# A change to a kernel

A Trainium2 kernel in raw Bass. Each change is traced through the code before it is run; then its result is given, and at the end why.

## The inputs

The reference program's inputs, by name, type and shape:

~~~text
x: float32 [12500, 256]
src: int32 [200000]
dst: int32 [200000]
edge_attr_96: float32 [200000, 96]
L0_gnn_u: float32 [8, 64]
L0_gnn_W1: float32 [608, 1024]
L0_gnn_b1: float32 [1024]
L0_gnn_W2: float32 [1024, 256]
L0_gnn_b2: float32 [256]
L1_gnn_W1: float32 [256, 256]
L1_gnn_att_src1: float32 [4, 64]
L1_gnn_att_dst1: float32 [4, 64]
L1_gnn_b1: float32 [256]
L1_gnn_W2: float32 [256, 256]
L1_gnn_att_src2: float32 [1, 256]
L1_gnn_att_dst2: float32 [1, 256]
L1_gnn_b2: float32 [256]
~~~

## The kernel

This version passes the check below. Parts that the changes do not touch are left out, as marked.

~~~python
import numpy as np
from contextlib import ExitStack, contextmanager
import concourse.bass as bass
from concourse import mybir
F32 = mybir.dt.float32
BF16 = mybir.dt.bfloat16
I32 = mybir.dt.int32
ALU = mybir.AluOpType
ACT = mybir.ActivationFunctionType
AX = mybir.AxisListType
P = 128
XF = 256
EF = 96
BIG = 1e30
LN_EPS = 1e-5
PAD_NODE = 1 << 20
GROUP = 23
TAPER = (12, 6, 5)
SLOTS = 3
PARTS = 4
PD = XF // PARTS
ROW = XF + 8
class Shapes:
    def __init__(self, nodes, edges):
        self.N, self.E = nodes, edges
        self.NT = -(-nodes // (14 * P)) * 14
        self.NP = self.NT * P
        self.ET = -(-edges // (32 * P)) * 32
        self.EP = self.ET * P
# ... lines 30 to 44 stand in the diff
    def sem(name):
        used.append(nc.alloc_semaphore(f"{tag}_{name}"))
        return used[-1]
    with ExitStack() as c:
        yield c, sem
    nc.clear_and_free_semaphores(used)
    nc.all_engine_barrier()
class Chain:
    def __init__(self, eng, sem):
        self.eng, self.sem, self.n = eng, sem, 0
    def mark(self, ins):
        ins.then_inc(self.sem, 1)
        self.n += 1
        return self.n
    def wait(self):
        self.eng.wait_ge(self.sem, self.n)
    def __call__(self, ins):
        self.mark(ins)
        self.wait()
def attention(nc, s, layer, H, keep, dr, io):
    EA = s.EA
    W = XF + 2 * H
    V = XF + H
    D = XF // H
    HP = H * P
    groups = s.groups
    last = groups[-1]
    table, rows_out, first = dr[f"table{layer}"], dr[f"sums{layer}"], dr[f"first{layer}"]
    with stage(nc, f"attention{layer}") as (c, sem):
        sb = lambda n, sh, dt=F32: c.enter_context(nc.sbuf_tensor(f"{n}{layer}", sh, dt))
        pb = lambda n, size=512: c.enter_context(nc.psum_tensor(f"{n}{layer}", [P, size], F32))
        rows = sb("rows_", [P, SLOTS, GROUP, ROW])
        ad = sb("ad_", [P, EA, H])
        own = sb("own_", [P, ROW])
        z = sb("z_", [P, GROUP, H])
        GH = GROUP * H
        zf = sb("zf_", [P, GH + H])
        carried_w = sb("carried_w_", [P, H])
        totals = sb("totals_", [P, PARTS, PD * (1 + GROUP)])
        mask = sb("mask_", [P, 2, PD * (1 + GROUP)])
        diag = sb("diag_", [P, H, P])
        flows = sb("flows_", [P, H, P])
        flowsT = sb("flowsT_", [P, H, P])
        top = sb("top_", [P, H])
        new = sb("new_", [P, H])
        old = sb("old_", [P, H])
        fix = sb("fix_", [P, ROW])
        turned = [pb(f"turned{i}_", 3 * 512) for i in range(2)]
        pB, pT = pb("pB_"), pb("pT_")
        pO = turned[0][:, 0:512]
        leaky = pB[:, 0:GROUP * H].rearrange("p (k h) -> p k h", h=H)
        fw = pB[:, P:P + H * GROUP].rearrange("p (h k) -> p h k", h=H)
        zm, fa = zf[:, 0:GH].rearrange("p (k h) -> p k h", h=H), zf[:, GH:GH + H]
        weights, fade = pT[:, 0:GH].rearrange("p (k h) -> p k h", h=H), pT[:, GH:GH + H]
        spare = rows[:, SLOTS - 1, :, :].rearrange("p k w -> p (k w)")
# ... lines 100 to 106 stand in the diff
        vec, zf_ready, w_ready = sem("vec_"), sem("zf_ready"), sem("w_ready")
        masked, summed, rowed = sem("masked"), sem("summed"), sem("rowed")
        tops_ready, tops_spread, fix_in, exponents, flows_ready = (sem(n) for n in ("tops_ready", "tops_spread", "fix_in", "exponents", "flows_ready"))
        flows_turned, flows_copied, carried, vec_t, fixed = (sem(n) for n in ("flows_turned", "flows_copied", "carried", "vec_t", "fixed"))
        block = c.enter_context(nc.Block())
        runs = lambda view: view.rearrange("(p e) -> p e", p=P)
        laid = lambda flat, size: flat[:, 0:PD * (1 + size)].rearrange("p (d k) -> p d k", k=1 + size)
        outv = rows_out.rearrange("(p e) f -> p (e f)", p=P)
        @block.sync
        def _(sp):
            if layer == 1:
                sp.dma_start(nat, runs(io["dst"][0:s.EAP])).then_inc(nat_in, 16)
                sp.dma_start(nat_prev, runs(io["dst_prev"][0:s.EAP])).then_inc(nat_in, 16)
            sp.wait_ge(keep["first_out"], 16 * s.NT * layer)
            sp.dma_start(ad[:, :, :].rearrange("p e h -> p (e h)"),
                         first[0:s.EAP, :].rearrange("(p e) h -> p (e h)", p=P)).then_inc(first_in, 16)
# ... lines 123 to 129 stand in the diff
                                 in_offset=bass.IndirectOffsetOnAxis(ap=keep["dst0"][:, 0:1], axis=0)).then_inc(own_in, 16)
# ... lines 131 to 147 stand in the diff
            p.indirect_dma_start(out=rows_out, out_offset=bass.IndirectOffsetOnAxis(ap=keep["head"][:, 0:1], axis=0),
                                 in_=fix[:, :], in_offset=None).then_inc(keep["sums_out"], 16)
        @block.tensor
        def _(pe):
            if layer == 1:
                pe.wait_ge(ends_ready, 1)
                pe.matmul(pB[:, 0:P], keep["ones"][:, :], diag[:, 0, :], start=True, stop=True).then_inc(ends_spread, 1)
            pe.wait_ge(tops_ready, 1)
            pe.matmul(pB[:, 0:HP], keep["ones"][:, :], diag[:, :, :].rearrange("p h q -> p (h q)"),
                      start=True, stop=True).then_inc(tops_spread, 1)
            pe.wait_ge(flows_ready, 2)
            for h in range(H):
                mm = pe.transpose(pT[:, h * P:(h + 1) * P], flows[:, h, :], keep["ident"][:, :])
# ... lines 161 to 167 stand in the diff
                mm = pe.matmul(pO[:, XF + h:XF + h + 1], flowsT[:, h, :], ends[:, XF + h:XF + h + 1], start=True, stop=True,
                               skip_group_check=True)
            mm.then_inc(carried, 1)
        @block.scalar
        def _(a):
            def spread_mask(g):
                if g.n > 1:
                    a.wait_ge(summed, PARTS * (g.n - 1))
                held = keep["same"][:, g.first:g.end].unsqueeze(1).to_broadcast([P, PD, g.size])
                a.activation(laid(mask[:, g.n % 2, :], g.size)[:, :, 1:], held, ACT.Copy).then_inc(masked, 1)
            if layer == 1:
                a.wait_ge(prepared, 1)
            spread_mask(groups[0])
            for g in groups:
                a.wait_ge(zf_ready, g.n + 1)
                both = GH + H if g.n else GH
                a.activation(pT[:, 0:both], zf[:, 0:both], ACT.Exp).then_inc(w_ready, 1)
                if g is not last:
# ... lines 186 to 192 stand in the diff
            a.wait_ge(exponents, 2)
            a.activation(flows[:, :, :], flows[:, :, :], ACT.Exp).then_inc(flows_ready, 1)
            a.activation(old[:, :], old[:, :], ACT.Exp).then_inc(flows_ready, 1)
            a.wait_ge(flows_turned, 1)
            a.activation(flowsT[:, :, :].rearrange("p h q -> p (h q)"), pT[:, 0:HP], ACT.Copy).then_inc(flows_copied, 1)
        @block.vector
        def _(v):
            link = Chain(v, vec)
            def prepare():
                chain = Chain(v, ready)
                same, off = keep["same"], keep["off"]
                v.wait_ge(nat_in, 32)
                chain(v.tensor_tensor(same[:, :], nat, nat_prev, ALU.is_equal))
                chain(v.tensor_copy(small[:, 0:1], nat[:, EA - 1:EA]))
                chain(v.tensor_scalar(diag[:, 0, :], keep["ident"][:, :], small[:, 0:1], None, ALU.mult))
                v.sem_inc(ends_ready, 1)
                chain(v.tensor_tensor_scan(lead[:, 1:EA], same[:, 1:EA], same[:, 1:EA], 1.0, ALU.mult, ALU.min))
                chain(v.tensor_reduce(small[:, 1:2], lead[:, 1:EA], AX.X, ALU.add))
                chain(v.scalar_tensor_tensor(out=keep["head"][:, :], in0=keep["pidx"][:, :], scalar=float(EA), in1=small[:, 1:2],
                                             op0=ALU.mult, op1=ALU.add))
                chain(v.memset(same[:, 0:1], 0.0))
                chain(v.tensor_scalar(off[:, 0:EA], same[:, :], -1.0, BIG, ALU.add, ALU.mult))
                chain(v.memset(off[:, EA:EA + 1], -BIG))
                chain(v.tensor_scalar(lower, keep["iota"][:, :], keep["pidx"][:, :], None, ALU.is_lt))
                chain(v.tensor_copy(small[:, 2:3], nat[:, 0:1]))
                v.wait_ge(ends_spread, 1)
                chain(v.scalar_tensor_tensor(out=keep["flow"][:, :], in0=pB[:, 0:P], scalar=small[:, 2:3], in1=lower,
                                             op0=ALU.is_equal, op1=ALU.mult))
                chain(v.tensor_scalar(keep["flow"][:, :], keep["flow"][:, :], -1.0, BIG, ALU.add, ALU.mult))
                v.sem_inc(prepared, 1)
            def destination_scores():
                v.wait_ge(first_in, 16)
                v.wait_ge(own_in, 16)
                link(v.tensor_copy(ad[:, 0, :], own[:, V:W]))
# ... lines 227 to 240 stand in the diff
                for h in range(H):
                    start = before(g)[:, V + h:V + h + 1] if g.n else -BIG
                    ins = v.tensor_tensor_scan(fw[:, h, 0:n], off[:, g.first:g.end], leaky[:, 0:n, h], start, ALU.add, ALU.max)
                link(ins)
                for h in range(H):
                    ins = v.tensor_tensor_scan(here[:, ::-1, V + h], off[:, g.first + 1:g.end + 1][:, ::-1],
                                               fw[:, h, 0:n][:, ::-1], -BIG, ALU.add, ALU.max)
                link(ins)
                ins = v.tensor_tensor(zm[:, 0:n, :], leaky[:, 0:n, :], here[:, :, V:W], ALU.subtract)
                if g.n:
                    ins = v.scalar_tensor_tensor(out=fa, in0=before(g)[:, V:W], scalar=off[:, g.first:g.first + 1],
                                                 in1=here[:, 0, V:W], op0=ALU.add, op1=ALU.subtract)
                ins.then_inc(zf_ready, 1)
            def carry_weights(g):
                v.wait_ge(w_ready, g.n + 1)
# ... lines 256 to 262 stand in the diff
                    start = carried_w[:, h:h + 1] if g.n else 0.0
                    v.tensor_tensor_scan(here[:, :, XF + h], keep["same"][:, g.first:g.end], weights[:, 0:g.size, h],
                                         start, ALU.mult, ALU.add)
            def turn(g, q):
                h = q * H // PARTS
                into = laid(turned[q % 2], g.size)
                if g.n:
                    size = groups[g.n - 1].size
# ... lines 271 to 277 stand in the diff
                if not q:
                    v.wait_ge(masked, g.n + 1)
                if g.n and q % 2 == 0:
                    v.wait_ge(rowed, 2 * (g.n - 1) + q // 2 + 1)
                n = PD * (1 + g.size)
                v.tensor_tensor_scan(totals[:, q, 0:n], mask[:, g.n % 2, 0:n], turned[q % 2][:, 0:n], 0.0,
                                     ALU.mult, ALU.add).then_inc(summed, 1)
            def running_sums(g):
                carried_at = carry_weights(g)
                first = turn(g, 0)
                sum_weights(g, carried_at)
                second = turn(g, 1)
                add_up(g, 0, first)
                add_up(g, 1, second)
                v.wait_ge(summed, PARTS * g.n + 1)
                third = turn(g, 2)
                v.wait_ge(summed, PARTS * g.n + 2)
                fourth = turn(g, 3)
                add_up(g, 2, third)
                add_up(g, 3, fourth)
            if layer == 1:
                prepare()
            for i in range(2):
                v.memset(laid(mask[:, i, :], GROUP)[:, :, 0], 0.0)
            destination_scores()
            for g in groups:
                maxima(g)
# ... lines 305 to 311 stand in the diff
                                 keep["flow"][:, :].unsqueeze(1).to_broadcast([P, H, P]), ALU.add))
            done(v.tensor_reduce(top[:, :], flows[:, :, :], AX.X, ALU.max))
            v.wait_ge(fix_in, 16)
            done(v.tensor_tensor(new[:, :], fix[:, V:W], top[:, :], ALU.max))
            v.tensor_tensor(flows[:, :, :], flows[:, :, :], new[:, :].unsqueeze(2).to_broadcast([P, H, P]),
                            ALU.subtract).then_inc(exponents, 1)
            v.tensor_tensor(old[:, :], fix[:, V:W], new[:, :], ALU.subtract).then_inc(exponents, 1)
            v.wait_ge(exponents, 2)
            done(v.tensor_copy(fix[:, V:W], new[:, :]))
            v.wait_ge(flows_ready, 2)
            done(v.tensor_tensor(fix[:, 0:XF].rearrange("p (h d) -> p h d", h=H), fix[:, 0:XF].rearrange("p (h d) -> p h d", h=H),
                                 old[:, :].unsqueeze(2).to_broadcast([P, H, D]), ALU.mult))
            done(v.tensor_tensor(fix[:, XF:V], fix[:, XF:V], old[:, :], ALU.mult))
            v.wait_ge(carried, 1)
            v.tensor_tensor(fix[:, 0:V], fix[:, 0:V], pO[:, 0:V], ALU.add).then_inc(fixed, 1)
            v.wait_ge(fixed, 1)
class At:
    def __init__(self, turn, k, per=2):
        self.turn, self.k, self.per = turn, k, per
        self.n = turn * per + k
        self.par = k % 2
        self.slot = k % per
        self.half = turn + k // per
    def plus(self, d):
        return At(self.turn, self.k + d, self.per)
def steps(eng, first, loop_first, loop_end, end, step, per=2):
    for n in range(first, loop_first):
        step(At(0, n, per), n)
    turns = max(0, (loop_end - loop_first) // per)
    if turns:
        with eng.Fori(0, turns) as turn:
            for k in range(per):
                step(At(turn, loop_first + k, per), None)
    for n in range(loop_first + per * turns, end):
        step(At(0, n, per), n)
def edge_chains(nc, s, io, dr, keep):
    NT, NP, ET = s.NT, s.NP, s.ET
    JB = 14
    NBL = NT // JB
    COUNTS = 3
    EW = s.EP // P
    G = next(g for g in range(16, 0, -1) if EW % g == 0)
    GB = G // 2
    BW = EW // 2
    BLOCKS = s.EP // 2
    NS = s.NT // 2
    HID = io["w1"].shape[1]
    HC = HID // P
    GF = io["u"].shape[1]
    N2 = 2 * P
    XB = 3
    NG = EW // G
    BUFS = 3
    with stage(nc, "edge_chains") as (c, sem):
        sb = lambda n, sh, dt=F32: c.enter_context(nc.sbuf_tensor(n, sh, dt))
        last_all = sb("last_all", [P, ET])
        ea = sb("ea", [P, BUFS, G, EF])
        duo = sb("duo", [P, 2, 2, GB, EF])
        run = sb("run", [P, BUFS, GB, 2, EF])
        begin = sb("begin_e", [P, 2, EF])
        last_run = sb("last_run", [P, 2, EF])
        nat = sb("nat", [P, EW], I32)
        nat_prev = sb("nat_prev", [P, EW], I32)
        same = sb("same_e", [P, EW])
        joins = sb("joins", [P, BW])
        parts_off = sb("parts_off", [P, BW])
        cut = sb("cut_e", [P, 2])
        count_i = sb("count_i", [P, EW], I32)
        place = last_all[:, 0:EW]
        first_i = sb("first_i", [P, 1], I32)
        dummy_i = sb("dummy_i", [P, 1], I32)
        head = sb("head", [P, 1])
        none = sb("none_e", [P, 1])
        head_i = sb("head_i", [P, 1], I32)
        first_f = sb("first_f", [P, NT])
        half_i = sb("half_i", [P, 2, NT], I32)
        half = sb("half", [P, 2, NT])
        filled = sb("filled_e", [P, NT])
        at_row = sb("at_row", [P, NT])
        whole = sb("whole", [P, 2])
# ... lines 392 to 421 left out
        rows = sb("dst_rows", [P, 2, JB, P], I32)
# ... lines 423 to 448 left out
        stored = [sem(f"run_stored{i}") for i in range(BUFS)]
# ... lines 450 to 463 left out
        runv = dr["rows"][0:BLOCKS, :].rearrange("(p b) f -> p b f", p=P)
# ... lines 465 to 478 left out
        def _(sp):
# ... lines 480 to 494 left out
            for q in range(2):
                sp.dma_start(dr["rows"][BLOCKS + q * P:BLOCKS + (q + 1) * P, :],
                             begin[:, :, :].rearrange("p m f -> p (m f)")).then_inc(blank_out, 16)
            for g in range(NG):
                if g == NG - 1:
                    sp.wait_ge(chained, 2 * GB * g + GB)
                    sp.dma_start(runv[:, g * GB:g * GB + GB // 2, :], run[:, g % BUFS, 0:GB // 2, :, :]
                                 .rearrange("p b m f -> p b (m f)")).then_inc(stored[g % BUFS], 16)
                    sp.wait_ge(chained, 2 * GB * (g + 1))
                    sp.dma_start(runv[:, g * GB + GB // 2:(g + 1) * GB, :], run[:, g % BUFS, GB // 2:GB, :, :]
                                 .rearrange("p b m f -> p b (m f)")).then_inc(stored[g % BUFS], 16)
# ... lines 506 to 510 left out
                sp.dma_start(runv[:, g * GB:(g + 1) * GB, :],
                             run[:, g % BUFS, :, :, :].rearrange("p b m f -> p b (m f)")).then_inc(stored[g % BUFS], 16)
# ... lines 513 to 519 left out
            for i in range(BUFS):
                sp.wait_ge(stored[i], 16 * len(range(i, NG, BUFS)) + 16 * (i == LAST))
            sp.wait_ge(blank_out, 32)
        @block.scalar
        def _(a):
# ... lines 525 to 570 left out
            for i, (c0, w) in enumerate(SPREADS):
# ... lines 572 to 595 left out
        def _(g):
# ... lines 597 to 608 left out
            for b in range(NBL):
# ... lines 610 to 612 left out
                for q in range(JB):
                    g.indirect_dma_start(
                        out=rows[:, b % 2, q, :], out_offset=None, in_=tiles_of("dst"),
# ... lines 616 to 620 left out
            for i in range(BUFS):
                g.wait_ge(stored[i], 16 * len(range(i, NG, BUFS)) + 16 * (i == LAST))
            g.indirect_dma_start(out=fix[:, :, :].rearrange("p m f -> p (m f)"), out_offset=None, in_=dr["rows"],
                                 in_offset=bass.IndirectOffsetOnAxis(ap=head_i[:, 0:1], axis=0)).then_inc(fix_in, 16)
            g.wait_ge(fixed, 2)
            g.indirect_dma_start(out=dr["rows"], out_offset=bass.IndirectOffsetOnAxis(ap=head_i[:, 0:1], axis=0),
                                 in_=fix[:, :, :].rearrange("p m f -> p (m f)"), in_offset=None).then_inc(keep["fix_out"], 16)
        @block.tensor
        def _(pe):
# ... lines 630 to 636 left out
            for i, (c0, w) in enumerate(SPREADS):
# ... lines 638 to 687 left out
        def _(v):
# ... lines 689 to 715 left out
            def whole_tiles(b):
                js = slice(b * JB, (b + 1) * JB)
                v.wait_ge(counted_act, JB * (b + 1))
                v.tensor_scalar(full_i[:, js], signs[:, js], 0.5, ET / 2, ALU.mult, ALU.add).then_inc(full_ready, 1)
            def edges_of_tile(b):
                js = slice(b * JB, (b + 1) * JB)
                v.wait_ge(rows_in[b % 2], 16 * JB * (b // 2 + 1))
                v.tensor_tensor(le[:, :, :], rows[:, b % 2, :, :], node[:, js].unsqueeze(2).to_broadcast([P, JB, P]),
# ... lines 724 to 727 left out
            def ends():
# ... lines 729 to 746 left out
            def blocks_of_nodes():
# ... lines 748 to 768 left out
                done(v.tensor_tensor(lone[:, 0:2, :], lone[:, 0:2, :], filled[:, :].unsqueeze(1).to_broadcast([P, 2, NT]),
                                     ALU.mult))
                done(v.tensor_scalar(lone[:, 2:4, :], lone[:, 0:2, :], -1.0, BIG, ALU.add, ALU.mult))
            def heads_of_runs():
                link = Chain(v, headed)
                v.wait_ge(counted, 3)
                link(v.scalar_tensor_tensor(out=place[:, 1:EW], in0=same[:, 1:EW], scalar=float(EW), in1=count_i[:, 1:EW],
                                            op0=ALU.mult, op1=ALU.add))
                link(v.memset(place[:, 0:1], float(EW)))
                link(v.tensor_reduce(head[:, :], place[:, :], AX.X, ALU.min))
                link(v.tensor_scalar(whole[:, 0:1], head[:, :], float(EW), None, ALU.is_ge))
                link(v.tensor_scalar(head_i[:, :], head[:, :], float(EW), None, ALU.min))
                link(v.tensor_scalar(head_i[:, :], head_i[:, :], 1, None, ALU.arith_shift_right))
                link(v.tensor_copy(head[:, :], head_i[:, :]))
                link(v.scalar_tensor_tensor(out=none[:, :], in0=head[:, :], scalar=0.0, in1=dummy_i[:, :],
                                            op0=ALU.is_equal, op1=ALU.mult))
                link(v.tensor_tensor(head[:, :], head[:, :], first_i[:, :], ALU.add))
                link(v.tensor_tensor(head[:, :], head[:, :], none[:, :], ALU.max))
                link(v.tensor_copy(head_i[:, :], head[:, :]))
                v.sem_inc(heads, 1)
                link(v.tensor_tensor(whole[:, 0:1], whole[:, 0:1], same[:, 0:1], ALU.mult))
                link(v.tensor_scalar(whole[:, 1:2], whole[:, 0:1], -1.0, BIG, ALU.add, ALU.mult))
                for m in range(2):
                    link(v.tensor_copy(wide[:, m, :], whole[:, m:m + 1].to_broadcast([P, EF])))
                v.sem_inc(heads, 1)
            def between(g):
# ... lines 795 to 798 left out
                if g == END_AT:
                    ends()
# ... lines 801 to 810 left out
            def pairs_of_edges(g):
# ... lines 812 to 814 left out
                for m, op in enumerate((ALU.add, ALU.max)):
# ... lines 816 to 818 left out
            for e in range(BW):
# ... lines 820 to 827 left out
                if k == 0:
                    v.wait_ge(paired, 2 * (g + 1))
                    if g >= BUFS:
                        v.wait_ge(stored[g % BUFS], 16 * (g // BUFS))
                if k == GB - 1 and g + 1 < NG:
                    pairs_of_edges(g + 1)
                for m, (by, op0, op1) in enumerate(((joins, ALU.mult, ALU.add), (parts_off, ALU.add, ALU.max))):
# ... lines 835 to 837 left out
                    v.scalar_tensor_tensor(out=run[:, g % BUFS, k, m, :], in0=before, scalar=by[:, e:e + 1],
# ... lines 839 to 872 left out
def node_mlp(nc, s, io, dr, keep):
# ... lines 874 to 876 left out
    H = 4
# ... lines 878 to 880 left out
    R = 3 * EF - 2 * P
    EA = s.EA
    BACK = 6
    with stage(nc, "node_mlp") as (c, sem):
# ... lines 885 to 920 left out
        zeros = sb("zeros", [P, EA])
# ... lines 922 to 958 left out
        def _(sp):
# ... lines 960 to 981 left out
            sp.dma_start(b2[:, :], io["b2"].unsqueeze(0).to_broadcast([P, XF])).then_inc(b2_in, 16)
# ... lines 983 to 988 left out
            for h in range(H):
                sp.dma_start(first1[:, h * EA:(h + 1) * EA], zeros[:, :]).then_inc(zeros_out, 16)
# ... lines 991 to 1000 left out
        def _(g):
            def lone_edges(n):
                for t in range(2):
                    for i in range(2):
                        g.indirect_dma_start(
                            out=lone_ea[:, n % 2, t, i, :], out_offset=None, in_=io["ea"],
                            in_offset=bass.IndirectOffsetOnAxis(ap=keep["gather"][:, 1 + i, 2 * n + t:2 * n + t + 1], axis=0),
                        ).then_inc(agg_in[n % 2], 16)
            def last_pairs(n):
                for t in range(2):
                    g.indirect_dma_start(
                        out=agg[:, n % 2, t, :], out_offset=None, in_=dr["rows"],
                        in_offset=bass.IndirectOffsetOnAxis(ap=keep["gather"][:, 0, 2 * n + t:2 * n + t + 1], axis=0),
                    ).then_inc(agg_in[n % 2], 16)
            def scores_to_edges(n):
                for j in range(2 * n, 2 * n + 2):
                    g.wait_ge(ald_ready, j + 1)
                    g.indirect_dma_start(
                        out=dr["first1"], out_offset=bass.IndirectOffsetOnAxis(ap=keep["first"][:, j:j + 1], axis=0),
# ... lines 1020 to 1036 left out
        def _(pe):
            pe.wait_ge(w1_in, 16 * 5)
            def products(at, kk):
                for h in range(2):
                    cols = slice((2 * kk + h) * P, (2 * kk + h + 1) * P)
# ... lines 1042 to 1045 left out
            def step(at, n):
                nxt, prev = at.plus(1), at.plus(-1)
                mlp = n is None or 0 <= n < NS
                if mlp:
                    pe.wait_ge(t_copied, at.n + 2)
                    pe.wait_ge(m1_added, at.n * KK + 2)
                    for h in range(2):
                        for kk in range(KK):
                            rows = slice(kk * R, (kk + 1) * R)
                            pe.matmul(pM1[kk][:, h * N2:(h + 1) * N2], w1r[rows, h, :], fT[rows, at.par, 2, :],
# ... lines 1056 to 1103 left out
        def _(a):
# ... lines 1105 to 1131 left out
            for m, name in enumerate(("g1_src", "g1_dst")):
                a.dma_start(att[:, m, :], io[name].rearrange("h d -> (h d)").unsqueeze(0)
                            .to_broadcast([P, XF])).then_inc(wg_in, 16)
            a.dma_start(g2b[:, :], io["g2_b"].unsqueeze(0).to_broadcast([P, XF])).then_inc(g2b_in, 16)
            a.dma_start(g1b[:, 0:XF], io["g1_b"].unsqueeze(0).to_broadcast([P, XF])).then_inc(g1b_in, 16)
            a.dma_start(wg2[:, :, 0:XF], io["g2_w"].rearrange("(k p) n -> p k n", p=P)).then_inc(late_in, 16)
            for m, name in enumerate(("g2_src", "g2_dst")):
                a.dma_start(att2[:, m, :], io[name].rearrange("h d -> (h d)").unsqueeze(0)
                            .to_broadcast([P, XF])).then_inc(late_in, 16)
            all_steps(a, step)
        @block.vector
        def _(v):
# ... lines 1144 to 1149 left out
            def statistics(at, w, src):
# ... lines 1151 to 1158 left out
                v.tensor_scalar(var[:, w, :].unsqueeze(2), mv[:, w, :, 1:2], LN_EPS, None, ALU.add).then_inc(var_ready[w], 1)
            def inverse(at, w):
# ... lines 1161 to 1163 left out
                v.scalar_tensor_tensor(out=nb[:, w, :].unsqueeze(2), in0=mv[:, w, :, 0:1], scalar=-1.0,
                                       in1=rstd[:, w, :].unsqueeze(2), op0=ALU.mult, op1=ALU.mult).then_inc(nb_ready[w], 1)
# ... lines 1166 to 1171 left out
            def biased(at, n):
# ... lines 1173 to 1176 left out
                v.tensor_tensor(x1b[:, at.par, :, :], x1[:, at.par, :, :],
                                g2b[:, :].unsqueeze(1).to_broadcast([P, 2, XF]), ALU.add).then_inc(x1b_ready, 1)
            def joined_edges(at, n):
# ... lines 1180 to 1184 left out
                for t in range(2):
                    for m, (op0, op1) in enumerate(kinds):
# ... lines 1187 to 1189 left out
                for t in range(2):
                    for m, (op0, op1) in enumerate(kinds):
# ... lines 1192 to 1195 left out
            def features(at):
                v.wait_ge(mids, at.n * 8 + 8)
                for t in range(2):
# ... lines 1199 to 1204 left out
                    ins = v.tensor_scalar(feat[:, at.par, t, 2 * P:3 * P].rearrange("p (g r) -> p g r", g=4),
                                          whole[:, 0, EF - R:EF].unsqueeze(1).to_broadcast([P, 4, R]),
                                          inv[:, bass.ds(j, 1)], None, ALU.mult)
                ins.then_inc(feat_ready, 1)
# ... lines 1209 to 1214 left out
            def residual(at):
# ... lines 1216 to 1218 left out
                v.tensor_tensor(res[:, at.par, :, :], res[:, at.par, :, :],
                                b2[:, :].unsqueeze(1).to_broadcast([P, 2, XF]), ALU.add).then_inc(res_ready, 1)
# ... lines 1221 to 1290 left out
class Shares:
    def __init__(self, nc, c, sem, s, layer, H, keep, dr):
        self.s, self.H, self.keep = s, H, keep
        self.W = XF + 2 * H
        self.CH = 2 * PER
        self.rows = dr[f"sums{layer}"]
        sb = lambda n, sh: c.enter_context(nc.sbuf_tensor(f"{n}_c{layer}", sh, F32))
        self.acc = sb("acc", [P, 2, self.CH, ROW])
        self.es, self.shares = sb("es", [P, s.NT, H]), sb("shares", [P, 2, s.NT, H])
        self.none, self.top, self.den = sb("none", [P, s.NT]), sb("top", [P, self.CH, H]), sb("den", [P, self.CH, H])
        self.acc_in = [sem("acc_in0"), sem("acc_in1")]
        self.exponents, self.exps = sem("exponents"), sem("exps")
        self.layer = layer
    def gather(self, g, n):
        for u in range(2):
            j = 2 * n + u
            g.indirect_dma_start(
                out=self.acc[:, n // PER % 2, j % self.CH, :], out_offset=None, in_=self.rows,
# ... lines 1309 to 1311 left out
        s, H, keep = self.s, self.H, self.keep
# ... lines 1313 to 1316 left out
    def maxima(self, v, chain, ch):
        H, js = self.H, slice(ch * self.CH, (ch + 1) * self.CH)
        ga, gb = self.shares[:, 0, js, :], self.shares[:, 1, js, :]
        v.wait_ge(self.acc_in[ch % 2], 16 * self.CH * (ch // 2 + 1))
        chain(v.tensor_tensor(ga, self.acc[:, ch % 2, :, XF + H:self.W],
                              self.none[:, js].unsqueeze(2).to_broadcast([P, self.CH, H]), ALU.add))
# ... lines 1323 to 1329 left out
    def divide(self, v, chain, ch):
        H, js = self.H, slice(ch * self.CH, (ch + 1) * self.CH)
# ... lines 1332 to 1337 left out
        chain(v.tensor_tensor(both, both, den.rearrange("p j h -> p (j h)").unsqueeze(1).to_broadcast([P, 2, self.CH * H]), ALU.mult))
def close_first(nc, s, H, io, dr, keep):
# ... lines 1340 to 1343 left out
    BUFS = 4
    AHEAD = 10
    LATE = 3
    with stage(nc, "close_first") as (c, sem):
# ... lines 1348 to 1387 left out
        def _(g):
# ... lines 1389 to 1391 left out
            for n in range(NS + LATE):
# ... lines 1393 to 1395 left out
                if n >= LATE:
                    g.wait_ge(ald_ready, n - LATE + 1)
                    for j in (2 * (n - LATE), 2 * (n - LATE) + 1):
                        g.indirect_dma_start(
                            out=dr["first2"], out_offset=bass.IndirectOffsetOnAxis(ap=keep["first"][:, j:j + 1], axis=0),
# ... lines 1401 to 1449 left out
        def _(v):
# ... lines 1451 to 1454 left out
            for n in range(NS + 1):
                if n < NS:
# ... lines 1457 to 1460 left out
                    v.tensor_tensor(t1[:, n % 2, :, :].rearrange("p t (h d) -> p t h d", h=H),
                                    sh.acc[:, n // PER % 2, 2 * n % sh.CH:2 * n % sh.CH + 2, 0:XF].rearrange("p t (h d) -> p t h d", h=H),
                                    two(sh.shares[:, 0], n).unsqueeze(3).to_broadcast([P, 2, H, D]), ALU.mult).then_inc(summed, 1)
                    v.wait_ge(own_in[n % AHEAD], 16 * (n // AHEAD + 1))
                    v.tensor_tensor(own[:, n % 2, :, :].rearrange("p t (h d) -> p (t h) d", h=H),
                                    hrow[:, n % AHEAD, :, :].rearrange("p t (h d) -> p (t h) d", h=H),
                                    two(sh.shares[:, 1], n).rearrange("p t h -> p (t h)").unsqueeze(2)
                                    .to_broadcast([P, 2 * H, D]), ALU.mult).then_inc(own_ready, 1)
# ... lines 1469 to 1481 left out
def close_last(nc, s, H, io, dr, keep):
    NT, NS = s.NT, s.NT // 2
    BUFS = 6
# ... lines 1485 to 1562 left out
def gnn_layer_then_gat(nc, s, io):
    H1, H2 = io["g1_src"].shape[0], io["g2_src"].shape[0]
    dram = lambda n, sh, dt=F32: nc.dram_tensor(n, sh, dt).ap()
    dr = dict(rows=dram("rows_d", [s.EP // 2 + 2 * P, 2 * EF]), pre=dram("pre_d", [s.NT // 2, P, io["w1"].shape[1] // P, 2 * P]),
              x1=dram("x1_d", [s.NP, XF]), wg2=dram("wg2_d", [P, 2, XF + 2]))
    for layer, H in ((1, H1), (2, H2)):
        dr[f"table{layer}"] = dram(f"table{layer}_d", [s.NP, ROW])
        dr[f"sums{layer}"] = dram(f"sums{layer}_d", [s.EAP, ROW])
        dr[f"first{layer}"] = dram(f"first{layer}_d", [s.EAP + s.NP, H])
    with ExitStack() as c:
        sb = lambda n, sh, dt=F32: c.enter_context(nc.sbuf_tensor(n, sh, dt))
        keep = dict(ident=sb("k_ident", [P, P]), iota=sb("k_iota", [P, P], BF16), ones=sb("k_ones", [P, P]),
# ... lines 1575 to 1577 left out
                    src=sb("k_src", [P, s.EA], I32), dst0=sb("k_dst0", [P, 1], I32), head=sb("k_head", [P, 1], I32),
                    same=sb("k_same", [P, s.EA]), off=sb("k_off", [P, s.EA + 1]), flow=sb("k_flow", [P, P]))
# ... lines 1580 to 1616 left out
~~~

## The check

Each version is built for the chip and then run in the instruction-level simulator with its race detector on. The run must end, and the outputs must be finite and agree with the reference within bounds. A version can fail by a data race, a semaphore race, a deadlock, NaN or inf, wrong values, a read of memory that it has not written, or a refusal by the build. The simulator fills memory that was never written with NaN and refuses most reads of bytes that still belong to an earlier tile.

## Change 1, to the kernel above

~~~diff
--- before.py
+++ after.py
@@ -30,15 +30,21 @@
         self.EA = -(-edges // (GROUP * P)) * GROUP
         self.EAP = self.EA * P
         self.groups = []
-        for size in [GROUP] * (self.EA // GROUP - 1) + list(TAPER):
+        for size in [GROUP] * (self.EA // GROUP - 1):
             self.groups.append(Group(self.groups, size))
+        for n, size in enumerate(TAPER):
+            self.groups.append(Group(self.groups, size, sum(TAPER[:n])))
 class Group:
-    def __init__(self, earlier, size):
-        self.n, self.size = len(earlier), size
+    def __init__(self, earlier, size, at=0):
+        self.n, self.size, self.at = len(earlier), size, at
         self.first = sum(g.size for g in earlier)
         self.end = self.first + size
-        self.slot, self.use = self.n % SLOTS, self.n // SLOTS
-        self.landed = 16 * (size + sum(g.size for g in earlier if g.slot == self.slot))
+        fills = sum(not g.at for g in earlier)
+        self.slot, self.use = (fills - (at > 0)) % SLOTS, (fills - (at > 0)) // SLOTS
+        self.by = SLOTS + sum(g.at > 0 for g in earlier) if at else self.slot
+        self.landed = 16 * (size + sum(g.size for g in earlier if g.by == self.by))
+        self.rows = slice(at, at + size)
+        self.last = at + size - 1
 @contextmanager
 def stage(nc, tag):
     used = []
@@ -100,7 +106,7 @@
         nat, nat_prev = spare[:, 0:EA].bitcast(I32), spare[:, EA:2 * EA].bitcast(I32)
         lead, small = spare[:, 2 * EA:3 * EA], spare[:, 3 * EA:3 * EA + 4]
         lower = flows[:, 0, :]
-        gath_in = [sem(f"gath_in{i}") for i in range(SLOTS)]
+        gath_in = [sem(f"gath_in{i}") for i in range(SLOTS + len(TAPER) - 1)]
         stored = [sem(f"stored{i}") for i in range(SLOTS)]
         own_in, first_in, nat_in = sem("own_in"), sem("first_in"), sem("nat_in")
         ready, ends_ready, ends_spread, prepared = sem("ready"), sem("ends_ready"), sem("ends_spread"), sem("prepared")
@@ -123,7 +129,7 @@
             for g in groups:
                 sp.wait_ge(rowed, 2 * g.n + 2)
                 sp.dma_start(outv[:, g.first * ROW:g.end * ROW],
-                             rows[:, g.slot, 0:g.size, :].rearrange("p k w -> p (k w)")).then_inc(stored[g.slot], 16)
+                             rows[:, g.slot, g.rows, :].rearrange("p k w -> p (k w)")).then_inc(stored[g.slot], 16)
         @block.gpsimd
         def _(p):
             p.indirect_dma_start(out=own[:, :], out_offset=None, in_=table,
@@ -131,17 +137,17 @@
             for g in groups:
                 if layer == 1 and g.n == SLOTS - 1:
                     p.wait_ge(prepared, 1)
-                if g.use:
+                if g.use and not g.at:
                     p.wait_ge(stored[g.slot], 16 * g.use)
                     p.wait_ge(summed, PARTS * (g.n - SLOTS + 1) + 1)
                 for k in range(g.size):
                     e = g.first + k
                     p.indirect_dma_start(
-                        out=rows[:, g.slot, k, :], out_offset=None, in_=table,
+                        out=rows[:, g.slot, g.at + k, :], out_offset=None, in_=table,
                         in_offset=bass.IndirectOffsetOnAxis(ap=keep["src"][:, e:e + 1], axis=0),
-                    ).then_inc(gath_in[g.slot], 16)
+                    ).then_inc(gath_in[g.by], 16)
             for i in range(SLOTS):
-                p.wait_ge(stored[i], 16 * len(groups[i::SLOTS]))
+                p.wait_ge(stored[i], 16 * sum(g.slot == i for g in groups))
             p.indirect_dma_start(out=fix[:, :], out_offset=None, in_=rows_out,
                                  in_offset=bass.IndirectOffsetOnAxis(ap=keep["head"][:, 0:1], axis=0)).then_inc(fix_in, 16)
             p.wait_ge(fixed, 1)
@@ -161,7 +167,7 @@
             mm.then_inc(flows_turned, 1)
             pe.wait_ge(flows_copied, 1)
             pe.wait_ge(rowed, 2 * len(groups))
-            ends = rows[:, last.slot, last.size - 1, :]
+            ends = rows[:, last.slot, last.last, :]
             for h in range(H):
                 pe.matmul(pO[:, h * D:(h + 1) * D], flowsT[:, h, :], ends[:, h * D:(h + 1) * D], start=True, stop=True,
                           skip_group_check=True)
@@ -186,7 +192,7 @@
                     spread_mask(groups[g.n + 1])
                 for q in range(PARTS):
                     a.wait_ge(summed, PARTS * g.n + q + 1)
-                    ins = a.activation(rows[:, g.slot, 0:g.size, q * PD:(q + 1) * PD],
+                    ins = a.activation(rows[:, g.slot, g.rows, q * PD:(q + 1) * PD],
                                        laid(totals[:, q, :], g.size)[:, :, 1:].rearrange("p d k -> p k d"), ACT.Copy)
                     if q % 2:
                         ins.then_inc(rowed, 1)
@@ -227,14 +233,14 @@
                 for h in range(H):
                     link(v.tensor_tensor_scan(ad[:, :, h], keep["same"][:, :], ad[:, :, h], 0.0, ALU.mult, ALU.add))
             def before(g):
-                return rows[:, groups[g.n - 1].slot, groups[g.n - 1].size - 1, :]
+                return rows[:, groups[g.n - 1].slot, groups[g.n - 1].last, :]
             def maxima(g):
                 n = g.size
-                here, off = rows[:, g.slot, 0:n, :], keep["off"]
+                here, off = rows[:, g.slot, g.rows, :], keep["off"]
                 if n < GROUP:
                     v.wait_ge(summed, PARTS * (g.n - 1))
                     v.memset(laid(mask[:, g.n % 2, :], n)[:, :, 0], 0.0)
-                v.wait_ge(gath_in[g.slot], g.landed)
+                v.wait_ge(gath_in[g.by], g.landed)
                 link(v.tensor_tensor(z[:, 0:n, :], here[:, :, XF:V], ad[:, g.first:g.end, :], ALU.add))
                 link(v.scalar_tensor_tensor(out=leaky[:, 0:n, :], in0=z[:, 0:n, :], scalar=0.2, in1=z[:, 0:n, :],
                                             op0=ALU.mult, op1=ALU.max))
@@ -256,7 +262,7 @@
                 if g.n:
                     return link.mark(v.tensor_tensor(carried_w[:, :], before(g)[:, XF:V], fade, ALU.mult))
             def sum_weights(g, at):
-                here = rows[:, g.slot, 0:g.size, :]
+                here = rows[:, g.slot, g.rows, :]
                 if g.n:
                     v.wait_ge(vec, at)
                 for h in range(H):
@@ -271,7 +277,7 @@
                     v.tensor_scalar(into[:, :, 0], laid(totals[:, q, :], size)[:, :, size], fade[:, h:h + 1], None, ALU.mult)
                 else:
                     v.memset(into[:, :, 0], 0.0)
-                return link.mark(v.tensor_tensor(into[:, :, 1:].rearrange("p d k -> p k d"), rows[:, g.slot, 0:g.size, q * PD:(q + 1) * PD],
+                return link.mark(v.tensor_tensor(into[:, :, 1:].rearrange("p d k -> p k d"), rows[:, g.slot, g.rows, q * PD:(q + 1) * PD],
                                                  weights[:, 0:g.size, h:h + 1].to_broadcast([P, g.size, PD]), ALU.mult))
             def add_up(g, q, at):
                 v.wait_ge(vec, at)
@@ -305,7 +311,7 @@
                 if g is last:
                     done = Chain(v, vec_t)
                     v.tensor_tensor(diag[:, :, :], keep["ident"][:, :].unsqueeze(1).to_broadcast([P, H, P]),
-                                    rows[:, g.slot, g.size - 1, V:W].unsqueeze(2).to_broadcast([P, H, P]), ALU.mult).then_inc(tops_ready, 1)
+                                    rows[:, g.slot, g.last, V:W].unsqueeze(2).to_broadcast([P, H, P]), ALU.mult).then_inc(tops_ready, 1)
                 running_sums(g)
             v.wait_ge(tops_spread, 1)
             done(v.tensor_tensor(flows[:, :, :], pB[:, 0:HP].rearrange("p (h q) -> p h q", h=H),
~~~

### Trace

1. The hunks, in order.
- `Shapes` and `Group`: the three taper groups get `at` 0, 12 and 18. `slot`, `use`, `by`, `landed`, `rows` and `last` are computed anew.
- `gath_in`: 3 + 3 - 1 = 5 semaphores instead of 3.
- Sync: the store reads `rows[:, g.slot, g.rows, :]` and still increments `stored[g.slot]`.
- Pool: the slot wait is skipped where `g.at` is set, the gather goes to row `g.at + k` and increments `gath_in[g.by]`, and the final `stored` counts change.
- Tensor: `ends` uses `last.last`.
- Scalar: the copy to `rows` goes to `g.rows`.
- Vector: `before`, `here`, the gather wait, `turn` and the `diag` source use the new indices.

2. Constructor arithmetic. Let F = `EA // GROUP - 1` be the number of full groups; take F = 7 as an example.
- Group 0: `fills` = 0, slot 0, use 0, `by` 0, `landed` = 16*23 = 368.
- Group 4: slot 1, use 1, `landed` = 16*(23+23) = 736.
- Group 7 (12 wide): `at` = 0, `fills` = 7, slot 1, use 2, `by` 1, `landed` = 16*(12+46) = 928.
- Group 8 (6 wide): groups 0 to 7 have `at` = 0, so `fills` = 8, less 1 is 7: slot 1, use 2. `by` = 3 + 0 = 3, `landed` = 96, rows 12:18, `last` = 17.
- Group 9 (5 wide): group 8 is not counted, so `fills` is again 8, less 1 is 7: slot 1. `by` = 3 + 1 = 4, `landed` = 80, rows 18:23, `last` = 22.

The widths add up to 23, so row 22 is the highest and lies inside `GROUP`. Index 4 is the last of the five semaphores. `first` and `end` are computed as before. The conditional in `by` covers the whole sum, so a group without `at` takes its slot.

3. Can a gather overwrite rows that are still being stored? Group 7 passes `p.wait_ge(stored[1], 16 * 2)`. Groups 1 and 4 each gave `stored[1]` 16, so 32 means that both stores have landed in full. The first store of the new fill needs `rowed` of group 7, which needs group 7's gathers, which follow this wait. No increment of the new fill can therefore meet it. Groups 8 and 9 skip the wait, but their gathers come after it in the same Pool program, and the bytes they overwrite (rows 12:23) belonged to group 4's store. That store is covered by the 32.

4. Can the skipped `summed` wait expose a read by the next group through `before`? Group 5 reads `rows[:, 1, 22, V:W]` as scan start and in `fa`, and `XF:V` for `carried_w`. Group 7 waits for `summed` >= 4*(7-3+1)+1 = 21, which is the first scan of group 5. That scan comes after `turn(g, 0)` and `add_up`, whose `v.wait_ge(vec, at)` covers a mark issued later than `carried_w`'s. The start and `fa` reads lie earlier still, before `zf_ready`, on which the exponent and `w_ready` depend. Row 22 is rewritten only by group 9, after group 7's wait. Closed by the value 21.

5. Which old waits disappear? In the old code groups 8 and 9 used slots 2 and 0 and needed those slots' stores. The new code writes nothing in these slots after groups 5 and 6, so those waits have nothing left to protect.

6. Could one taper group's arrivals satisfy another's wait? The gathers of 7, 8 and 9 can all be in flight together. Under the old `gath_in[g.slot]` they would share one semaphore, and the Trainium skill's DMA page warns that the count can then be filled by the later transfer. Here they use `gath_in[1]`, `[3]` and `[4]`; vector waits for 928, 96 and 80, each the full total on its semaphore at that point. For full groups, group 4's gathers wait for group 1's store, which follows vector's 368 on `gath_in[1]`. No mixing remains.

7. The stores of 7, 8 and 9 do share `stored[1]` and may overlap. Who waits between them? Only the final Pool loop: slot 1 holds groups 1, 4, 7, 8, 9, so the wait is 80; slot 0 holds 0, 3, 6 for 48; slot 2 holds 2, 5 for 32. Five stores give exactly 80, so the wait is met only when all have landed. The `fix` gather from `rows_out` follows it. The old total for `groups[i::SLOTS]` would have been wrong, and it is replaced.

8. Do neighbours in one slot now collide? While group 8 runs, sync reads rows 0:12 for group 7, Pool may still write rows 18:23, scalar may still write columns 0:256 of rows 0:12, and vector works on rows 12:18. The row ranges are disjoint. The one crossing is `before(8)` = row 11, columns `XF` onward, beside scalar's columns below 256 and sync's read. Vector only reads row 11 there, so read meets read.

9. Are row 11's values complete when read? `V:W` is written by the reverse scan of group 7, closed by `link(ins)`. `XF:V` is written by `sum_weights(7)`; later marked vector work and its waits (`add_up`, then `link` in the next `maxima`) stand between it and `carry_weights(8)`. `rowed` is incremented by scalar after the later `summed` values of the group, so the store also follows these writes.

10. `spare` and the small cases. In layer 1 slot 2 holds `nat` and its scratch. With F >= 2 the first fill of slot 2 is group 2, where `g.n == SLOTS - 1` makes Pool wait for `prepared`. With F = 2 that is the 12-wide group, and the other two follow in program order. With F = 0 or 1 slot 2 is never gathered; a final wait for 0 is met at once.

11. Ends and shapes. `ends` and `diag` read row 22 of slot 1, the last edge of group 9. `groups[g.n - 1].last` is 22 after a full group, then 11, then 17. `totals`, `mask`, `turned` and `weights` still go by `g.size`, so the PSUM layout is unchanged. `g.rows` keeps rows contiguous for the store's `(k w)`, whose width matches `outv`: 6*264 on both sides. The reversed view of `here` is taken inside the slice and goes down from row 17 to 12. Scalar and vector already write this tensor; no operand changes memory.

12. Deadlock? Pool waits less, and every other wait keeps its producer. Group 7's Pool wait needs group 4's store and group 5's first scan, neither of which depends on group 7. Two more semaphores in one stage are small against the 256 on the core, of which some are reserved, and their totals are awaited by vector before the block ends and the clear.

13. Weighing. No step leaves a fault. The riskiest new access is the unguarded gather of the 6- and 5-wide groups into rows 12:23 of a slot in use. It is closed by the 12-wide group's `p.wait_ge(stored[g.slot], 16 * g.use)` and the `summed` wait in the same Pool program, and its completion by `gath_in[g.by]`. The forecast is a pass.

Verdict before the run: it passes the check (chance of passing: 92 in 100).

### Result

The version passed the check.

## Why change 1 passed

A near version failed with a semaphore race:

~~~text
SemaphoreRace: DVE (I-23355) waits for semaphore $104 attention1_gath_in1 >= 8288, which can be met by Pool (I-19352) (incremented it to 8112), Pool (I-19355) (incremented it to 8128), Pool (I-19358) (incremented it to 8144), Pool (I-19361) (incremented it to 8160), Pool (I-19364) (incremented it to 8176), Pool (I-19367) (incremented it to 8192), Pool (I-19370) (incremented it to 8208), Pool (I-19373) (incremented it to 8224), Pool (I-19376) (incremented it to 8240), Pool (I-19379) (incremented it to 8256), Pool (I-19382) (incremented it to 8272), Pool (I-19385) (incremented it to 8288) and also by Pool (I-19385) (incremented it to 8288), Pool (I-19388) (incremented it to 8304), Pool (I-1939 [cut]
~~~

From that version to this one:

~~~diff
--- before.py
+++ after.py
@@ -42,5 +42,6 @@
         fills = sum(not g.at for g in earlier)
         self.slot, self.use = (fills - (at > 0)) % SLOTS, (fills - (at > 0)) // SLOTS
-        self.landed = 16 * (size + sum(g.size for g in earlier if g.slot == self.slot))
+        self.by = SLOTS + sum(g.at > 0 for g in earlier) if at else self.slot
+        self.landed = 16 * (size + sum(g.size for g in earlier if g.by == self.by))
         self.rows = slice(at, at + size)
         self.last = at + size - 1
@@ -106,5 +107,5 @@
         lead, small = spare[:, 2 * EA:3 * EA], spare[:, 3 * EA:3 * EA + 4]
         lower = flows[:, 0, :]
-        gath_in = [sem(f"gath_in{i}") for i in range(SLOTS)]
+        gath_in = [sem(f"gath_in{i}") for i in range(SLOTS + len(TAPER) - 1)]
         stored = [sem(f"stored{i}") for i in range(SLOTS)]
         own_in, first_in, nat_in = sem("own_in"), sem("first_in"), sem("nat_in")
@@ -145,5 +146,5 @@
                         out=rows[:, g.slot, g.at + k, :], out_offset=None, in_=table,
                         in_offset=bass.IndirectOffsetOnAxis(ap=keep["src"][:, e:e + 1], axis=0),
-                    ).then_inc(gath_in[g.slot], 16)
+                    ).then_inc(gath_in[g.by], 16)
             for i in range(SLOTS):
                 p.wait_ge(stored[i], 16 * sum(g.slot == i for g in groups))
@@ -240,5 +241,5 @@
                     v.wait_ge(summed, PARTS * (g.n - 1))
                     v.memset(laid(mask[:, g.n % 2, :], n)[:, :, 0], 0.0)
-                v.wait_ge(gath_in[g.slot], g.landed)
+                v.wait_ge(gath_in[g.by], g.landed)
                 link(v.tensor_tensor(z[:, 0:n, :], here[:, :, XF:V], ad[:, g.first:g.end, :], ALU.add))
                 link(v.scalar_tensor_tensor(out=leaky[:, 0:n, :], in0=z[:, 0:n, :], scalar=0.2, in1=z[:, 0:n, :],
~~~

The easiest place to break is the completion of the three taper gathers. All now land in one slot, and the 6- and 5-wide groups skip the slot wait, so Pool can have all three in flight.

The near version counted them on `gath_in[g.slot]`. Its message shows vector waiting for `attention1_gath_in1` >= 8288. 8288 = 16*(22*23 + 12), so that is the 12-wide group's `landed`. The values 8112 to 8288 are its 12 gathers; Pool (I-19388), which takes the count to 8304, is the first gather of the 6-wide group. Its increments could replace those of a 12-wide gather not yet landed.

Here `self.by` sends the 6- and 5-wide groups to semaphores 3 and 4, with `landed` 96 and 80. `gath_in[1]` ends at 8288, so that wait needs every increment.

The rule comes from the message (a wait must not be reachable through an increment it did not count, unless that increment is ordered after the wait or after the increments the wait counted) and from the Trainium skill's DMA page, which says that transfers in flight sharing a semaphore can fill each other's count.

Overwriting the old rows is closed by `p.wait_ge(stored[g.slot], 16 * g.use)` and the `summed` wait, passed by the 12-wide group before the later gathers in Pool's program.

On a chip. No chip run of this version is shown, and a pass in the simulator leaves that open.

The trace in hindsight. The forecast was right. Step 6 decided it: it asked whether one taper group's arrivals could satisfy another's wait, named the fault of sharing by slot, and closed it with separate semaphores. The near run shows exactly that fault. The example of seven full groups is smaller than the run, where 8288 implies 22 full fills of slot 1 before the 12-wide group, hence 67 full groups, but 67 and 7 both give slot 1. The pass settles for the simulator the doubts of steps 3, 4, 7 and 8: reuse of the slot, the row read through `before`, the shared `stored[1]` and the disjoint rows. The small cases of step 10 were not run.

To carry over. When several groups of DMAs are moved into one buffer slot and may be in flight together, check that each group whose arrival is awaited separately has its own semaphore, or shares one only with groups whose increments its wait counts or that are ordered after that wait or after the increments it counts, and that its target is the full count on it at that point.
